# A change to a kernel

A Trainium2 kernel in raw Bass. Each change is traced through the code before it is run; then its result is given, and at the end why.

## The inputs

The reference program's inputs, by name, type and shape:

~~~text
x: float32 [64, 32, 256]
ctx_1024: float32 [64, 257, 256]
mask_Bx1xSxS2_bf0: bool [64, 1, 32, 257]
L0_xattn_q_w: float32 [256, 256]
L0_xattn_q_b: float32 [256]
L0_xattn_k_w: float32 [256, 256]
L0_xattn_k_b: float32 [256]
L0_xattn_v_w: float32 [256, 256]
L0_xattn_v_b: float32 [256]
L0_xattn_o_w: float32 [256, 256]
L0_xattn_o_b: float32 [256]
L0_attn_Wq: float32 [256, 256]
L0_attn_bq: float32 [256]
L0_attn_Wk: float32 [256, 256]
L0_attn_bk: float32 [256]
L0_attn_Wv: float32 [256, 256]
L0_attn_bv: float32 [256]
L0_attn_Wo: float32 [256, 256]
L0_attn_bo: float32 [256]
L0_ffn_weight: float8_e4m3fn [256, 256]
L0_ffn_weight_scale: float32 []
L0_ffn_bias: float32 [256]
L1_xattn_w_q: float32 [256, 256]
L1_xattn_b_q: float32 [256]
L1_xattn_w_k: float32 [256, 256]
L1_xattn_b_k: float32 [256]
L1_xattn_w_v: float32 [256, 256]
L1_xattn_b_v: float32 [256]
L1_xattn_w_o: float32 [256, 256]
L1_xattn_b_o: float32 [256]
L1_attn_gate_w1: float32 [256, 64]
L1_attn_gate_b1: float32 [64]
L1_attn_gate_w2: float32 [64, 32]
L1_attn_gate_b2: float32 [32]
L1_attn_U_w: float32 [256, 32]
L1_attn_V_w: float32 [256, 32]
L1_attn_conv_w: float32 [256, 3]
L1_attn_out_w: float32 [32, 256]
L1_attn_out_b: float32 [256]
L1_ffn_router_w: float32 [256, 8]
L1_ffn_router_b: float32 [8]
L1_ffn_sw1: float32 [256, 512]
L1_ffn_sb1: float32 [512]
L1_ffn_sw2: float32 [512, 256]
L1_ffn_sb2: float32 [256]
L1_ffn_rw1: float32 [8, 256, 512]
L1_ffn_rb1: float32 [8, 512]
L1_ffn_rw2: float32 [8, 512, 256]
L1_ffn_rb2: float32 [8, 256]
~~~

## The kernel

This version passes the check below. Parts that the changes do not touch are left out, as marked.

~~~python
from contextlib import ExitStack
import numpy as np
import concourse.bass as bass
from concourse import mybir
F32 = mybir.dt.float32
F32R = mybir.dt.float32r
BF16 = mybir.dt.bfloat16
I32 = mybir.dt.int32
U8 = mybir.dt.uint8
FP8 = mybir.dt.float8e4
ALU = mybir.AluOpType
ACT = mybir.ActivationFunctionType
AX = mybir.AxisListType
B, S, D = 64, 32, 256
SK = 257
SP = SK + SK % 2
P = 128
NT = B * S // P
BT = P // S
H, DH = 16, 16
G = H // BT
L = BT
LAST = 32 + 2 * G
KC = D // P
U = 4
R, GH = 32, 64
E, HID = 8, 512
HM = HID // P
TG = 4
TOP = 2
SLOTS = (TOP * B * S + E * (P - 1)) // P
SB = 4
EPS = 1e-5
MASKED = -1e30
CAUSAL = -1e9
def build(nc, a):
    with ExitStack() as ctx:
        def sb(name, shape, dt=F32):
            return ctx.enter_context(nc.sbuf_tensor(name, shape, dt))
        def sem(name):
            return ctx.enter_context(nc.semaphore(name))
        x1_weights = ctx.enter_context(ExitStack())
        def x1_sb(name, shape, dt=F32):
            return x1_weights.enter_context(nc.sbuf_tensor(name, shape, dt, side="right"))
        class Scratch(ExitStack):
            def __call__(self, name, shape, dt=F32):
                return self.enter_context(nc.sbuf_tensor(name, shape, dt))
        psum = ctx.enter_context(nc.psum_tensor("psum", [P, 8, 512], F32))
# ... lines 49 to 62 left out
        chain = sem("chain")
        chained = [0]
        passed = {}
        def hold(eng, semaphore, count):
            if eng not in passed:
                passed[eng] = sem(f"passed_{len(passed)}")
            eng.wait_ge(semaphore, count)
            eng.sem_inc(passed[eng], 1)
        def link(dve, ins, n=1):
            ins.then_inc(chain, 1)
            chained[0] += 1
            dve.wait_ge(chain, chained[0])
# ... lines 75 to 85 left out
        def act_sqrt(act, n):
            nc.scalar.preload_act_table(ACT.Sqrt)
            act.wait_ge(var_ready, layers.index(n) + 1)
            nc.scalar.activation(ln_tmp[:, 0, :], ln_mv[:, :, 1], ACT.Sqrt, bias=eps[:, 0:1]).then_inc(sqrt_ready, 1)
# ... lines 90 to 100 left out
        def dve_normalise(t, out):
            return nc.vector.tensor_scalar(out, x[:, t, :], ln_mv[:, t, 0:1], ln_rstd[:, bass.ds(t, 1)],
                                           ALU.subtract, ALU.mult)
        class Small:
            def __init__(self, name, cross):
                self.name, self.cross = name, cross
# ... lines 107 to 126 left out
        def bank(u, k):
            return psum[:, 2 * u + k, :]
        def steps(eng, step):
            for s in range(U):
                step(lambda d: (s - d, (s - d) % U), lambda d: s - d >= 0)
            with eng.Fori(1, NT // U) as i:
                for u in range(U):
                    step(lambda d: (U * i + u - d, (u - d) % U), lambda d: True)
            for s in range(NT, NT + U):
                step(lambda d: (s - d, (s - d) % U), lambda d: s - d < NT)
# ... lines 137 to 256 left out
        def take_heads(src, dst):
            for l in range(L):
                q = slice(S * l, S * l + S)
                v = src[q].rearrange("p k (j l d) -> p l (k j) d", l=L, d=DH)[:, l]
                ins = nc.scalar.copy(dst[q], v.rearrange("p (g b) d -> p g b d", g=G))
            return ins
        def spread_heads(copy, src, dst):
            for r in range(2):
                for rb in range(2):
                    v = src[64 * rb:64 * rb + 64, 0:D].rearrange("p (bb j r q) -> p r bb j q", bb=BT // 2, j=L // 2, r=2)[:, r]
                    w = dst[64 * r:64 * r + 64].rearrange("p j (bb rb) q -> p rb bb j q", rb=2)[:, rb]
                    ins = copy(w, v)
            return ins
# ... lines 270 to 334 left out
        def spread_keys(eng, dst, src):
            return eng.tensor_tensor(
                dst.rearrange("p b (l q) -> p b l q", l=L),
                src.rearrange("p (b q) -> p b q", b=BT).unsqueeze(2).broadcast_to([P, BT, L, S]),
                head_scale[:].unsqueeze(1).unsqueeze(3).broadcast_to([P, BT, L, S]), ALU.mult)
# ... lines 340 to 349 left out
        def row_stats(dve, t, updated, count, stats):
            hold(dve, updated, count)
            nc.vector.bn_stats(bn_out[:, t, :], x[:, t, :]).then_inc(stats, 1)
        def pool_bias(pool, norm_ready, x_biased, bias_ready, b_o):
            pool.wait_ge(bias_ready, 1)
            with pool.Fori(0, NT) as t:
                pool.wait_ge(norm_ready, t + 1)
                nc.gpsimd.tensor_tensor(x[:, t, :], x[:, t, :], b_o, ALU.add).then_inc(x_biased, 1)
# ... lines 358 to 380 left out
        ROUNDS = NT // U
# ... lines 382 to 463 left out
            def normalise(i):
                for u in range(U):
                    t = U * i + u
                    nc.scalar.activation(f8_xn[:, i % 2, u, :], x[:, t, :], ACT.Identity, bias=f8_shift[:, t:t + 1],
                                         scale=ln_rstd[:, t:t + 1]).then_inc(f8["norm_ready"], 1)
            def scale(i):
                act.wait_ge(f8["inv_ready"], i + 1)
                for u in range(U):
                    v = f8_xn[:, i % 2, u, :]
                    nc.scalar.activation(v, v, ACT.Identity, scale=f8_inv[:, u:u + 1]).then_inc(f8["scaled"], 1)
# ... lines 474 to 503 left out
        J = BT * G
# ... lines 505 to 539 left out
        def context_high(act, t, par, k):
            act.wait_ge(x1["ctx_loaded"], 16 * (t + 1))
            nc.scalar.activation(x1_cs[par][0][:, k, :], x1_ctx[:, k, :], ACT.Copy).then_inc(x1["ctx_high"], 1)
        def mask(act, t, par):
            act.wait_ge(x1["mask_loaded"], 16 * (t + 1))
            nc.scalar.activation(x1_mask[par][:, 0:SK], x1_mask8[:], ACT.Copy).then_inc(x1["mask_ready"], 1)
        def queries_high(act, t):
            nc.scalar.activation(x1_qhigh[:].rearrange("p h g c -> p g h c"),
                                 x1_qT[:, :, bass.ds(t * P, P)].rearrange("p g (h c) -> p g h c", h=2),
                                 ACT.Copy).then_inc(x1["q_high"], 1)
# ... lines 550 to 570 left out
        ORDER = [(0, "k0", 1, 0), (1, "k1", 1, 0), (2, "plT", 1, -1), (3, "v", 1, 0),
# ... lines 572 to 574 left out
        PIECES = len(ORDER)
        LEAD = 13
        HJ = J // 2
        STACK = 2 * 32 + HJ
        def kv_bank(n):
            return psum[:, n % 2, :]
        def place(kind, b=0):
            return next(n for n, (_, k, bb, _) in enumerate(ORDER) if (k, bb) == (kind, b))
        def kv_count(n, t):
            return PIECES // 2 * (t + 1) + n // 2 - (LEAD // 2 - n % 2)
        def kv_free(eng, n, t):
            eng.wait_ge(x1[f"kv{n % 2}_free"], kv_count(n, t))
        def kv_done(eng, n, t):
            eng.wait_ge(x1[f"kv{n % 2}_done"], kv_count(n, t))
        def kv_taken(eng, n, t):
            eng.wait_ge(x1[f"kv{n % 2}_free"], kv_count(n, t) + 1)
        def x1_tiles(eng, tile):
            tile(0, 0, False, True, True)
            with eng.Fori(0, (NT - 2) // 2) as i:
                for n in range(2):
                    tile(2 * i + (1 + n), (1 + n) % 2, True, True, True)
            tile(NT - 1, (NT - 1) % 2, True, True, False)
            tile(NT, NT % 2, True, False, False)
        def exact(out, pairs, first, last, **kw):
            for n, (v, w) in enumerate(pairs):
                mm = nc.tensor.matmul(out, v, w, start=(first and n == 0), stop=(last and n == len(pairs) - 1), **kw)
            return mm
        def parts(v, w):
            return ((v[0], w[0]), (v[0], w[1]), (v[1], w[0]))
# ... lines 604 to 637 left out
        def x1_no_piece(pe, n, t):
            kv_free(pe, n, t)
            pe.sem_inc(x1[f"kv{n % 2}_done"], 1)
            pe.sem_inc(x1[f"kv{n % 2}_free"], 1)
# ... lines 642 to 651 left out
            def last_key(t, h):
                kv_taken(pe, place("plT", h), t)
                nc.tensor.matmul(psum[:, 6 + h, :], x1_plT[:], x1_vlbd[:, h, :, :].rearrange("p j d -> p (j d)"),
                                 start=False, stop=True, skip_group_check=True).then_inc(x1["last_done"], 1)
# ... lines 656 to 791 left out
            def inverse(h, n):
                c = slice(h * HJ, (h + 1) * HJ)
                nc.vector.tensor_scalar(x1_void[:, c], x1_nmax[:, c], 1e10, 0.0, ALU.mult, ALU.mult)
                nc.vector.reciprocal(x1_rinv[:, c], x1_sum[:, c]).then_inc(x1["rinv_ready"], 1)
                dve.wait_ge(x1["rinv_ready"], 2 * n + 1)
                nc.vector.tensor_tensor(x1_rinv[:, c], x1_rinv[:, c], x1_void[:, c], ALU.add).then_inc(x1["rinv_ready"], 1)
            def heads(h, n):
                dve.wait_ge(x1["rinv_ready"], 2 * n + 2)
                dve.wait_ge(x1["last_done"], n + 1)
                c = slice(h * HJ, (h + 1) * HJ)
                pick_heads(psum[:, 6 + h:7 + h, :], x1_rinv[:, c], x1_o[:, c, :]).then_inc(x1["heads_ready"], 1)
# ... lines 803 to 851 left out
        def x1_context(pool, t, par):
            high, low = x1_cs[par]
            pool.wait_ge(x1["ctx_high"], KC * (t + 1))
            nc.gpsimd.tensor_tensor(low[:], x1_ctx[:], high[:].bitcast(F32), ALU.subtract).then_inc(x1["ctx_split"], 1)
        def x1_pool(pool):
            def queries(t):
                own = x1_qT[:, :, bass.ds(t * P, P)].rearrange("p g (h c) -> p g h c", h=2)
                hold(pool, x1["q_high"], t + 1)
                nc.gpsimd.tensor_tensor(x1_qlow[:].rearrange("p h g c -> p g h c"), own, x1_qhigh[:].rearrange("p h g c -> p g h c").bitcast(F32),
                                        ALU.subtract).then_inc(x1["q_low"], 1)
# ... lines 862 to 905 left out
        mx = {s: sem(f"mix1_{s}") for s in (
            "weights_loaded", "taps_ready", "bias_ready", "norm_ready", "xT_done", "xT_ready", "huv_done", "h_ready",
            "gate_done", "gate_ready", "sum_ready", "gu_ready", "glob_ready", "out_done", "x_biased", "x_updated", "stats_ready")}
        def turned(u):
            return psum[:, 5 + 2 * (u // 2), (u % 2) * D:(u % 2 + 1) * D]
        def mix_vector(dve):
# ... lines 912 to 920 left out
            def normalise(i):
                if i > 0:
                    dve.wait_ge(mx["xT_done"], U * i)
                for u in range(U):
                    dve_normalise(U * i + u, sm_xn[:, u, :]).then_inc(mx["norm_ready"], 1)
            normalise(0)
            for i in range(ROUNDS):
# ... lines 928 to 930 left out
                dve.wait_ge(mx["huv_done"], i + 1)
                dve.wait_ge(mx["h_ready"], i + 1)
                nc.vector.tensor_tensor_scan(mx_sum[on_u, :], mx_keep[on_v, :], psum[on_v, 1, :], 0.0, ALU.mult,
                                             ALU.add).then_inc(mx["sum_ready"], 1)
# ... lines 935 to 946 left out
        def mix_tensor(pe):
            pe.wait_ge(mx["weights_loaded"], 16 * 8)
            def turn(i):
                for u in range(U):
                    pe.wait_ge(mx["norm_ready"], U * i + u + 1)
                    for k in range(KC):
                        mm = nc.tensor.transpose(turned(u)[:, k * P:(k + 1) * P], sm_xn[:, u, k * P:(k + 1) * P], ident[:])
                    mm.then_inc(mx["xT_done"], 1)
            turn(0)
            pe.wait_ge(mx["taps_ready"], 3 * KC + 4)
            for i in range(ROUNDS):
                xT = mx_xT[i % 2]
                pe.wait_ge(mx["xT_ready"], U * (i + 1))
                for k in range(KC):
                    mm = nc.tensor.matmul(psum[:, 1, :], mx_w[:, k, :], xT[:, 1, k, 1:1 + U * P], start=(k == 0), stop=(k == KC - 1))
                mm.then_inc(mx["huv_done"], 1)
                for u in range(U):
                    if i > 0:
                        pe.wait_ge(mx["x_updated"], U * (i - 1) + u + 1)
                    for k in range(KC):
                        for j in range(3):
                            nc.tensor.matmul(bank(u, 0)[:, k * P:(k + 1) * P], xT[:, j, k, u * P + j:(u + 1) * P + j],
                                             mx_taps[:, k, j, :], start=(k == 0 and j == 0), stop=False, skip_group_check=True)
                    if u == 0:
                        pe.wait_ge(mx["h_ready"], i + 1)
                        nc.tensor.matmul(psum[on_u, 3, :], mx_w2[:], mx_h[:], start=True, stop=True).then_inc(mx["gate_done"], 1)
                        if i + 1 < ROUNDS:
                            turn(i + 1)
                pe.wait_ge(mx["glob_ready"], i + 1)
                for u in range(U):
                    nc.tensor.matmul(bank(u, 0)[:, 0:D], mx_glob[on_u, u * P:(u + 1) * P], mx_wo[on_u, :], start=False, stop=True,
                                     skip_group_check=True).then_inc(mx["out_done"], 1)
        def mix_scalar(act):
            act_sqrt(act, "mix1")
            nc.scalar.preload_act_table(ACT.Sigmoid)
            act.wait_ge(mx["taps_ready"], 3 * KC + 4)
            def take(i):
                for u in range(U):
                    act.wait_ge(mx["xT_done"], U * i + (u // 2 + 1) * 2)
                    for j, (s0, s1) in enumerate(((0, S - 1), (0, S), (1, S))):
                        src = turned(u).rearrange("p (k b s) -> p k b s", k=KC, b=BT)
                        dst = mx_xT[i % 2][:, j, :, 1 + u * P:1 + (u + 1) * P].rearrange("p k (b s) -> p k b s", b=BT)
                        ins = nc.scalar.activation(dst[:, :, :, s0:s1], src[:, :, :, s0:s1], ACT.Copy)
                    ins.then_inc(mx["xT_ready"], 1)
            take(0)
            for i in range(ROUNDS):
                act.wait_ge(mx["huv_done"], i + 1)
                nc.scalar.activation(mx_h[:], psum[0:GH, 1, :], ACT.Relu, bias=mx_b1[:, 0:1]).then_inc(mx["h_ready"], 1)
                act.wait_ge(mx["gate_done"], i + 1)
                nc.scalar.activation(mx_gate[on_u, :], psum[on_u, 3, :], ACT.Sigmoid, bias=mx_b2[on_u, 0:1]).then_inc(mx["gate_ready"], 1)
                if i + 1 < ROUNDS:
                    take(i + 1)
        me_ws = sb("me_ws", [P, 2, 1024])
        me_b1 = sb("me_b1", [P, HM])
        me_b2 = sb("me_b2", [P, D])
        me_rw = sb("me_rw", [P, KC, E])
        me_rb = sb("me_rb", [P, E])
        me_before = sb("me_before", [P, E, E])
        me = {s: sem(f"moe1_{s}") for s in (
            "weights_loaded", "experts_loaded", "lT_done", "lT_ready", "logits_done", "logits_read", "exp_ready", "sel_ready", "counted",
            "slots_ready", "expert_ready", "rows_written", "stored", "mixed")}
        used = {"norm_ready": "norm_ready", "xT_done": "qT_done", "xT_ready": "qT_ready", "up_done": "exponent_ready", "h_ready": "magic_ready", "down_done": "out_done", "acc_ready": "x_updated", "x_biased": "x_biased", "s_biased": "scaled", "s_h_ready": "q_ready", "s_up_done": "amax_ready", "hT_done": "added", "hT_ready": "stats_ready"}
        me.update({s: f8[was] for s, was in used.items()})
        later = {"sT_done": "xT_done", "sT_ready": "xT_ready", "y_done": "out_done", "y_ready": "x_updated"}
        me.update({s: mx[was] for s, was in later.items()})
        def ready(eng, name, n):
            eng.wait_ge(me[name], (NT if name in used or name in later else 0) + n)
        row_loaded = [sem(f"moe1_row_loaded{u}") for u in range(SB)]
        y_stored = [sem(f"moe1_y_stored{u}") for u in range(SB)]
        y_gathered = [sem(f"moe1_y_gathered{gr}") for gr in range(NT // TG)]
        me_rows = nc.dram_tensor("moe1_rows", (SLOTS * P, D), F32).ap()
        me_outs = nc.dram_tensor("moe1_outs", (SLOTS * P, D), F32).ap()
        NG = NT // TG
        PAIRS = U // 2
        def turned_tokens(i, v):
            return psum[:, PAIRS * (i % 2) + v, :]
        def logits():
            return psum[:, 7, 0:NT * E].rearrange("p (t e) -> p t e", t=NT)
        def counts(k):
            return psum[:, 6, k * NT * E:(k + 1) * NT * E]
        def moe_prep_vector(dve):
            dve.wait_ge(me["weights_loaded"], 16 * 11)
            dve_rstd(dve, "moe1")
            for t in range(NT):
                dve_normalise(t, me_xn[:, t, :]).then_inc(me["norm_ready"], 1)
        def moe_prep_tensor(pe):
            pe.wait_ge(me["weights_loaded"], 16 * 11)
            def turn(i):
                for v in range(PAIRS):
                    for n in range(2):
                        t = U * i + 2 * v + n
                        ready(pe, "norm_ready", t + 1)
                        for k in range(KC):
                            mm = nc.tensor.transpose(turned_tokens(i, v)[:, (n * KC + k) * P:(n * KC + k + 1) * P],
                                                     me_xn[:, t, k * P:(k + 1) * P], ident[:])
                    mm.then_inc(me["xT_done"], 1)
            turn(0)
            for i in range(NG):
                if i + 1 < NG:
                    turn(i + 1)
                ready(pe, "xT_ready", PAIRS * (i + 1))
                if i >= 2:
                    pe.wait_ge(me["lT_ready"], i - 1)
                for k in range(KC):
                    mm = nc.tensor.matmul(psum[0:E, 4 + i % 2, :], me_rw[:, k, :], me_xT[:, k, i * U * P:(i + 1) * U * P],
                                          start=(k == 0), stop=(k == KC - 1))
                mm.then_inc(me["lT_done"], 1)
            pe.wait_ge(me["lT_ready"], NG)
            for t in range(NT):
                mm = nc.tensor.transpose(psum[:, 7, t * E:(t + 1) * E], me_lT[:, t * P:(t + 1) * P], ident[0:E, 0:E])
            mm.then_inc(me["logits_done"], 1)
        def moe_prep_scalar(act):
            act_sqrt(act, "moe1")
            def turn(i):
                for v in range(PAIRS):
                    n = PAIRS * i + v
                    ready(act, "xT_done", n + 1)
                    nc.scalar.activation(me_xT[:, :, n * 2 * P:(n + 1) * 2 * P].rearrange("p k (u s) -> p k u s", u=2),
                                         turned_tokens(i, v).rearrange("p (u k s) -> p k u s", u=2, k=KC),
                                         ACT.Copy).then_inc(me["xT_ready"], 1)
            turn(0)
            for i in range(NG):
                if i + 1 < NG:
                    turn(i + 1)
                act.wait_ge(me["lT_done"], i + 1)
                nc.scalar.activation(me_lT[:, i * U * P:(i + 1) * U * P], psum[0:E, 4 + i % 2, :], ACT.Copy).then_inc(me["lT_ready"], 1)
            act.wait_ge(me["logits_read"], 1)
            nc.scalar.activation(me_pr[:], me_pr[:], ACT.Exp).then_inc(me["exp_ready"], 1)
        def moe_gates(dve):
            wide = [P, NT, E]
            dve.wait_ge(me["logits_done"], 1)
            link(dve, nc.vector.tensor_tensor(me_pr[:], logits(), me_rb[:].unsqueeze(1).broadcast_to(wide), ALU.add))
            link(dve, nc.vector.tensor_reduce(me_st[:], me_pr[:], AX.X, ALU.max))
            nc.vector.tensor_tensor(me_pr[:], me_pr[:], me_st[:].unsqueeze(2).broadcast_to(wide), ALU.subtract).then_inc(me["logits_read"], 1)
            dve.wait_ge(me["exp_ready"], 1)
            link(dve, nc.vector.tensor_reduce(me_st[:], me_pr[:], AX.X, ALU.add))
            link(dve, nc.vector.reciprocal(me_st[:], me_st[:]))
            link(dve, nc.vector.tensor_tensor(me_pr[:], me_pr[:], me_st[:].unsqueeze(2).broadcast_to(wide), ALU.mult))
            full = [P, NT, E, E]
            mine, other = me_pr[:].unsqueeze(3).broadcast_to(full), me_pr[:].unsqueeze(2).broadcast_to(full)
            link(dve, nc.vector.tensor_tensor(me_cmp, other, mine, ALU.is_equal))
            link(dve, nc.vector.tensor_tensor(me_cmp, me_cmp, me_before[:].unsqueeze(1).broadcast_to(full), ALU.mult))
            link(dve, nc.vector.tensor_tensor(me_cmp2, other, mine, ALU.is_gt))
            link(dve, nc.vector.tensor_tensor(me_cmp, me_cmp, me_cmp2, ALU.add))
            link(dve, nc.vector.tensor_reduce(me_rank[:], me_cmp, AX.X, ALU.add))
            nc.vector.tensor_scalar(me_sel[:].rearrange("p e t -> p t e"), me_rank[:], 2.0, None, ALU.is_lt).then_inc(me["sel_ready"], 1)
            for c in range(TOP):
                link(dve, nc.vector.tensor_scalar(me_pick[:, c], me_rank[:], float(c), None, ALU.is_equal))
        def moe_slots(dve):
            dve.wait_ge(me["counted"], 1)
            wide = [P, E, NT]
            before, count = (counts(k).rearrange("p (e t) -> p e t", e=E) for k in range(2))
            link(dve, nc.vector.tensor_tensor_scan(me_run[:].rearrange("p e t -> p (e t)"), me_keep[:], counts(1), 0.0, ALU.mult, ALU.add))
            link(dve, nc.vector.tensor_scalar(me_whole[:], me_run[:, :, NT - 1], float(P - 1), None, ALU.add))
            link(dve, nc.vector.tensor_scalar(me_whole[:], me_whole[:], B * S * TOP - P, None, ALU.bitwise_and))
            link(dve, nc.vector.tensor_copy(me_size[:], me_whole[:]))
            link(dve, nc.vector.tensor_tensor_scan(me_end[:], me_one[:], me_size[:], 0.0, ALU.mult, ALU.add))
            link(dve, nc.vector.tensor_tensor(me_size[:], me_end[:], me_size[:], ALU.subtract))
            link(dve, nc.vector.tensor_tensor(me_run[:], me_run[:], me_size[:].unsqueeze(2).broadcast_to(wide), ALU.add))
            link(dve, nc.vector.tensor_tensor(me_run[:], me_run[:], count, ALU.subtract))
            link(dve, nc.vector.tensor_tensor(me_run[:], me_run[:], before, ALU.add))
            both = [P, TOP, NT, E]
            link(dve, nc.vector.tensor_tensor(me_prod[:], me_pick[:],
                                              me_run[:].rearrange("p e t -> p t e").unsqueeze(1).broadcast_to(both), ALU.mult))
            link(dve, nc.vector.tensor_reduce(me_slot_f[:], me_prod[:], AX.X, ALU.add))
            nc.vector.tensor_copy(me_slot[:], me_slot_f[:]).then_inc(me["slots_ready"], 1)
            tiles = [1, SLOTS, E]
            link(dve, nc.vector.tensor_tensor(me_past[:], me_end[0:1].unsqueeze(1).broadcast_to(tiles),
                                              me_first[0:1].unsqueeze(2).broadcast_to(tiles), ALU.is_le))
            link(dve, nc.vector.tensor_reduce(me_owner_f[:], me_past[:], AX.X, ALU.add))
            nc.vector.tensor_scalar(me_owner[:], me_owner_f[:], float(E - 1), None, ALU.min).then_inc(me["expert_ready"], 1)
            link(dve, nc.vector.tensor_tensor(me_prod[:], me_pick[:], me_pr[:].unsqueeze(1).broadcast_to(both), ALU.mult))
            link(dve, nc.vector.tensor_reduce(me_gate[:], me_prod[:], AX.X, ALU.add))
        def shared_psum(gr, tau):
            return psum[:, 4 + tau // 2, (tau % 2) * D:(tau % 2) * D + D]
        def shared_tensor(pe, groups):
            def up(gr):
                for m in range(HM):
                    if gr > 0:
                        ready(pe, "h_ready", HM * (gr - 1) + m + 1)
                    for k in range(KC):
                        mm = nc.tensor.matmul(psum[:, m, :], me_ws[:, 0, k * HID + m * P:k * HID + (m + 1) * P],
                                              me_xT[:, k, gr * TG * P:(gr + 1) * TG * P], start=(k == 0), stop=(k == KC - 1))
                    mm.then_inc(me["up_done"], 1)
            def down(gr):
                if gr > 0:
                    ready(pe, "acc_ready", TG * gr)
                for m in range(HM):
                    ready(pe, "h_ready", HM * gr + m + 1)
                    for tau in range(TG):
                        mm = nc.tensor.matmul(shared_psum(gr, tau), me_h[:, gr % 2, m, tau * P:(tau + 1) * P],
                                              me_ws[:, 1, m * D:(m + 1) * D], start=(m == 0 and tau % 2 == 0),
                                              stop=(m == HM - 1), skip_group_check=True)
                mm.then_inc(me["down_done"], 1)
            up(groups[0])
            up(groups[1])
            for gr in groups:
                if gr == 0:
                    count_tokens(pe)
                down(gr)
                if gr + 2 in groups:
                    up(gr + 2)
        def count_tokens(pe):
            pe.wait_ge(me["sel_ready"], 1)
            for k in range(2):
                mm = nc.tensor.matmul(psum[:, 6, k * NT * E:(k + 1) * NT * E], me_count[:, k, :],
                                      me_sel[:].rearrange("p e t -> p (e t)"), start=(k == 0), stop=(k == 1), skip_group_check=True)
            mm.then_inc(me["counted"], 1)
        def shared_scalar(act, groups):
            for gr in groups:
                for m in range(HM):
                    if gr > 1:
                        ready(act, "down_done", gr - 1)
                    ready(act, "up_done", HM * gr + m + 1)
                    nc.scalar.activation(me_h[:, gr % 2, m, :], psum[:, m, :], ACT.Gelu, bias=me_b1[:, m:m + 1]).then_inc(me["h_ready"], 1)
        def shared_vector(dve, groups):
            for gr in groups:
                ready(dve, "down_done", gr + 1)
                ready(dve, "x_biased", TG * (gr + 1))
                for tau in range(TG):
                    t = TG * gr + tau
                    nc.vector.tensor_tensor(x[:, t, :], shared_psum(gr, tau), x[:, t, :], ALU.add).then_inc(me["acc_ready"], 1)
        def expert_of(eng, i):
            return eng.value_load(me_owner[0:1, i:i + 1], min_val=0, max_val=E - 1)
        def slot_tensor(pe):
            pe.wait_ge(me["expert_ready"], 1)
            pe.wait_ge(me["experts_loaded"], 16 * (E + 2))
            ready(pe, "h_ready", HM * NG)
            ready(pe, "acc_ready", NT)
            def turn(i):
                pe.wait_ge(row_loaded[i % SB], 16 * (i // SB + 1))
                if i >= 2:
                    ready(pe, "sT_ready", i - 1)
                for k in range(KC):
                    mm = nc.tensor.transpose(psum[:, 4 + i % 2, k * P:(k + 1) * P], me_row[:, i % SB, k * P:(k + 1) * P], ident[:])
                mm.then_inc(me["sT_done"], 1)
            turn(0)
            e = expert_of(pe, 0)
            for i in range(SLOTS + 1):
                if i > 0:
                    ready(pe, "s_h_ready", i)
                    if i > 2:
                        ready(pe, "hT_ready", i - 2)
                    for m in range(HM):
                        mm = nc.tensor.transpose(psum[:, 2 + (i - 1) % 2, m * P:(m + 1) * P], me_sh[:, (i - 1) % 2, m * P:(m + 1) * P], ident[:])
                    mm.then_inc(me["hT_done"], 1)
                if i < SLOTS:
                    ready(pe, "sT_ready", i + 1)
                    if i >= 2:
                        ready(pe, "s_biased", i - 1)
                    for k in range(KC):
                        w = me_w[:, bass.ds(e, 1), 0, k * HID:(k + 1) * HID].rearrange("p e c -> p (e c)")
                        mm = nc.tensor.matmul(psum[:, i % 2, :], me_sT[:, i % 2, k, :], w, start=(k == 0), stop=(k == KC - 1))
                    mm.then_inc(me["s_up_done"], 1)
                if i > 0:
                    ready(pe, "hT_ready", i)
                    if i > 2:
                        ready(pe, "y_ready", i - 2)
                    for m in range(HM):
                        w = me_w[:, bass.ds(own, 1), 1, m * D:(m + 1) * D].rearrange("p e c -> p (e c)")
                        mm = nc.tensor.matmul(psum[:, 6 + (i - 1) % 2, 0:D], me_hT[:, (i - 1) % 2, m, :], w, start=(m == 0), stop=(m == HM - 1))
                    mm.then_inc(me["y_done"], 1)
                own = e
                if i + 1 < SLOTS:
                    turn(i + 1)
                    e = expert_of(pe, i + 1)
        def slot_scalar(act):
            def turn(i):
                ready(act, "sT_done", i + 1)
                if i >= 2:
                    ready(act, "s_up_done", i - 1)
                nc.scalar.activation(me_sT[:, i % 2].rearrange("p k s -> p (k s)"), psum[:, 4 + i % 2, 0:D], ACT.Copy).then_inc(me["sT_ready"], 1)
            turn(0)
            for i in range(SLOTS):
                if i + 1 < SLOTS:
                    turn(i + 1)
                ready(act, "s_biased", i + 1)
                if i >= 2:
                    ready(act, "hT_done", i - 1)
                nc.scalar.activation(me_sh[:, i % 2, :], me_sb[:, i % 2, :], ACT.Gelu).then_inc(me["s_h_ready"], 1)
        def slot_vector(dve):
            dve.wait_ge(me["expert_ready"], 1)
            dve.wait_ge(me["experts_loaded"], 16 * (E + 2))
            e = expert_of(dve, 0)
            for i in range(SLOTS + 1):
                if i < SLOTS:
                    ready(dve, "s_up_done", i + 1)
                    if i >= 2:
                        ready(dve, "s_h_ready", i - 1)
                    b = me_eb1[:, bass.ds(e, 1), :].rearrange("p e c -> p (e c)")
                    nc.vector.tensor_tensor(me_sb[:, i % 2, :], psum[:, i % 2, :], b, ALU.add).then_inc(me["s_biased"], 1)
                if i > 0:
                    ready(dve, "y_done", i)
                    if i > SB:
                        dve.wait_ge(y_stored[(i - 1) % SB], 16 * ((i - 1) // SB))
                    b = me_eb2[:, bass.ds(own, 1), :].rearrange("p e c -> p (e c)")
                    nc.vector.tensor_tensor(me_y[:, (i - 1) % SB, :], psum[:, 6 + (i - 1) % 2, 0:D], b, ALU.add).then_inc(me["y_ready"], 1)
                own = e
                if i + 1 < SLOTS:
                    e = expert_of(dve, i + 1)
                if i < SLOTS:
                    ready(dve, "hT_done", i + 1)
                    if i >= 2:
                        ready(dve, "y_done", i - 1)
                    nc.vector.tensor_copy(me_hT[:, i % 2].rearrange("p m s -> p (m s)"), psum[:, 2 + i % 2, :]).then_inc(me["hT_ready"], 1)
        def mix_experts(dve, tokens):
            for t in tokens:
                dve.wait_ge(y_gathered[t // TG], 16 * TOP * TG)
                link(dve, nc.vector.scalar_tensor_tensor(out=x[:, t, :], in0=me_got[:, 0, t, :], scalar=me_gate[:, 0, t:t + 1], in1=x[:, t, :],
                                               op0=ALU.mult, op1=ALU.add))
                nc.vector.scalar_tensor_tensor(out=x[:, t, :], in0=me_got[:, 1, t, :], scalar=me_gate[:, 1, t:t + 1], in1=x[:, t, :],
                                               op0=ALU.mult, op1=ALU.add).then_inc(me["mixed"], 1)
        def moe_pool(pool):
            pool.wait_ge(me["weights_loaded"], 16 * 11)
            for t in range(NT):
                ready(pool, "norm_ready", t + 1)
                nc.gpsimd.tensor_tensor(x[:, t, :], x[:, t, :], me_b2[:], ALU.add).then_inc(me["x_biased"], 1)
            pool.wait_ge(me["slots_ready"], 1)
            for t in range(NT):
                for c in range(TOP):
                    nc.gpsimd.indirect_dma_start(me_rows, bass.IndirectOffsetOnAxis(me_slot[:, c, t:t + 1], 0), me_xn[:, t, :],
                                                 None).then_inc(me["rows_written"], 16)
            for u in range(SB):
                pool.wait_ge(y_stored[u], 16 * len(range(u, SLOTS, SB)))
            for t in range(NT):
                for c in range(TOP):
                    nc.gpsimd.indirect_dma_start(me_got[:, c, t, :], None, me_outs,
                                                 bass.IndirectOffsetOnAxis(me_slot[:, c, t:t + 1], 0)).then_inc(y_gathered[t // TG], 16)
        def moe_sync(sp):
            sp.wait_ge(mx["norm_ready"], 1)
            sp.wait_ge(mx["xT_done"], 1)
            sp.wait_ge(mx["xT_ready"], 1)
            sp.wait_ge(mx["x_biased"], 1)
            for dst, src in ((me_keep, "keep"), (me_one, "one"), (me_first, "first"), (me_count, "count")):
                sp.dma_start(dst[:], a[f"moe1_{src}"]).then_inc(me["weights_loaded"], 16)
            for e in range(E):
                sp.dma_start(me_w[:, e], a["moe1_w"][e]).then_inc(me["experts_loaded"], 16)
            for dst, src in ((me_eb1, "eb1"), (me_eb2, "eb2")):
                sp.dma_start(dst[:], a[f"moe1_{src}"]).then_inc(me["experts_loaded"], 16)
            sp.wait_ge(me["rows_written"], 16 * TOP * NT)
            def load(i):
                if i >= SB:
                    ready(sp, "sT_done", i - SB + 1)
                sp.dma_start(me_row[:, i % SB, :], me_rows[i * P:(i + 1) * P, :]).then_inc(row_loaded[i % SB], 16)
            for i in range(SB):
                load(i)
            for i in range(SLOTS):
                if i + SB < SLOTS:
                    load(i + SB)
                ready(sp, "y_ready", i + 1)
                sp.dma_start(me_outs[i * P:(i + 1) * P, :], me_y[:, i % SB, :]).then_inc(y_stored[i % SB], 16)
            for gr in range(NG):
                sp.wait_ge(me["mixed"], TG * (gr + 1))
                sp.dma_start(out_tiles[:, TG * gr:TG * (gr + 1), :], x[:, TG * gr:TG * (gr + 1), :]).then_inc(me["stored"], 16)
            sp.wait_ge(me["stored"], 16 * NG)
        with Scratch() as scratch:
            for c in smalls:
                c.w_qkv = scratch(f"{c.name}_w_qkv", [P, KC, 3 * D])
                c.w_o = scratch(f"{c.name}_w_o", [P, KC, D])
                c.b_qk = scratch(f"{c.name}_b_qk", [P, 2 * D])
                c.b_v = scratch(f"{c.name}_b_v", [P, KC, P])
                c.b_o = scratch(f"{c.name}_b_o", [P, D])
            sm_xT = scratch("sm_xT", [P, U, KC, P])
            sm_cT = scratch("sm_cT", [P, U, KC, P])
            sm_qk = scratch("sm_qk", [P, U, 2, D])
            sm_cosd = scratch("sm_cosd", [P, 2, D])
            sm_sind = scratch("sm_sind", [P, 2, D])
            sm_vbd = scratch("sm_vbd", [P, U, G, BT, 64])
            sm_kbd = scratch("sm_kbd", [P, U, KC, BT, P])
            sm_qT = scratch("sm_qT", [P, U, KC, P])
            sm_p = scratch("sm_p", [P, U, BT * G, S])
            sm_max = scratch("sm_max", [P, U, BT * G])
            sm_sum = scratch("sm_sum", [P, U, BT * G])
            sm_rinv = scratch("sm_rinv", [P, U, BT * G])
            sm_pT = scratch("sm_pT", [P, U, BT * G, S])
            sm_o = scratch("sm_o", [P, U, BT * G, DH])
            sm_oT = scratch("sm_oT", [P, U, KC, BT, S])
            f8_xn = scratch("f8_xn", [P, 2, U, D])
            f8_magic = scratch("f8_magic", [P, U, D])
            f8_q = scratch("f8_q", [P, U, D], BF16)
            f8_qT = scratch("f8_qT", [P, U, KC, P], BF16)
            f8_amax = scratch("f8_amax", [P, U])
            f8_scale = scratch("f8_scale", [P, U])
            f8_inv = scratch("f8_inv", [P, U])
            f8_total = scratch("f8_total", [P, 2, U])
            f8_shift = scratch("f8_shift", [P, NT])
            f8_int = scratch("f8_int", [P, KC * D], I32)
            f8_mag = scratch("f8_mag", [P, KC * D], I32)
            f8_high = scratch("f8_high", [P, KC * D])
            f8_byte = scratch("f8_byte", [P, KC * D], U8)
        with Scratch() as scratch:
            x1_xT = scratch("x1_xT", [P, KC, U * P])
            x1_qT = scratch("x1_qT", [P, G, NT * P])
            x1_mask = [scratch(f"x1_mask{n}", [P, SP], BF16) for n in range(2)]
            x1_wks = [scratch(f"x1_wk{n}", [P, KC, D], F32R) for n in ("h", "l")]
            x1_wvs = [scratch(f"x1_wv{n}", [P, KC, D], F32R) for n in ("h", "l")]
            x1_cs = [[scratch(f"x1_ctx{par}{n}", [P, KC, BT * SP + LAST], F32R) for n in ("h", "l")] for par in range(2)]
            x1_qhigh = scratch("x1_qhigh", [P, 2, G, 2 * S], F32R)
            x1_qlow = scratch("x1_qlow", [P, 2, G, 2 * S], F32R)
            x1_qh = scratch("x1_qh", [P, 2, G, 2, P], F32R)
            x1_ql = scratch("x1_ql", [P, 2, G, 2, P], F32R)
            x1_k = scratch("x1_k", [P, 2, G, SP], F32R)
            x1_v = scratch("x1_v", [P, 2, 2, D])
# ... lines 1350 to 1366 left out
            mx_gu = scratch("mx_gu", [GH + R, U * P])
            mx_glob = scratch("mx_glob", [GH + R, U * P])
        x1_weights.close()
        with Scratch() as scratch:
            me_xT = scratch("me_xT", [P, KC, NT * P])
            me_h = scratch("me_h", [P, 2, HM, TG * P])
            me_xn = scratch("me_xn", [P, NT, D])
            me_w = scratch("me_w", [P, E, 2, 1024])
            me_eb1 = scratch("me_eb1", [P, E, HID])
            me_eb2 = scratch("me_eb2", [P, E, D])
            me_count = scratch("me_count", [P, 2, P])
            me_keep = scratch("me_keep", [P, E * NT])
            me_one = scratch("me_one", [P, E])
            me_first = scratch("me_first", [P, SLOTS])
            me_pr = scratch("me_pr", [P, NT, E])
            me_st = scratch("me_st", [P, NT])
            me_rank = scratch("me_rank", [P, NT, E])
            me_sel = scratch("me_sel", [P, E, NT])
            me_pick = scratch("me_pick", [P, TOP, NT, E])
            me_prod = scratch("me_prod", [P, TOP, NT, E])
            me_run = scratch("me_run", [P, E, NT])
            me_whole = scratch("me_whole", [P, E], I32)
            me_size = scratch("me_size", [P, E])
            me_end = scratch("me_end", [P, E])
            me_slot_f = scratch("me_slot_f", [P, TOP, NT])
            me_slot = scratch("me_slot", [P, TOP, NT], mybir.dt.uint32)
            me_gate = scratch("me_gate", [P, TOP, NT])
            me_past = scratch("me_past", [1, SLOTS, E])
            me_owner_f = scratch("me_owner_f", [1, SLOTS])
            me_owner = scratch("me_owner", [1, SLOTS], I32)
            me_row = scratch("me_row", [P, SB, D])
            me_sT = scratch("me_sT", [P, 2, KC, P])
            me_sb = scratch("me_sb", [P, 2, HID])
            me_sh = scratch("me_sh", [P, 2, HID])
            me_hT = scratch("me_hT", [P, 2, HM, P])
            me_y = scratch("me_y", [P, SB, D])
            me_lT = me_h[0:E, 0].rearrange("e m s -> e (m s)")
            me_cmp, me_cmp2 = (v[:].rearrange("p a (t e f) -> p (a t) e f", e=E, f=E) for v in (me_sb, me_sh))
        with Scratch() as scratch:
            scratch("me_shared", [P, KC * NT * P + 2 * HM * TG * P])
            me_got = scratch("me_got", [P, TOP, NT, D])
        block = ctx.enter_context(nc.Block())
        @block.sync
        def _(sp):
            for i in range(NT // U):
                sp.dma_start(x[:, U * i:U * (i + 1), :], x_tiles[:, U * i:U * (i + 1), :]).then_inc(x_loaded[i], 16)
            for dst, src in ((ident, "ident"), (eps, "eps"), (head_scale, "head_scale"), (rope_cos, "rope_cos"),
                             (rope_sin, "rope_sin"), (causal, "causal"), (hide, "hide"),
                             (row_pick, "row_pick")):
                sp.dma_start(dst[:], a[src]).then_inc(consts_loaded, 16)
            sp.dma_start(f8_bits[:], a["ffn0_w"]).then_inc(f8["weights_loaded"], 16)
            sp.dma_start(f8_ws[:], a["ffn0_ws"]).then_inc(f8["weights_loaded"], 16)
            sp.dma_start(f8_bias[:], a["ffn0_bias"]).then_inc(f8["weights_loaded"], 16)
            for c in smalls:
                for w, dst in (("w_qkv", c.w_qkv), ("w_o", c.w_o), ("b_qk", c.b_qk), ("b_v", c.b_v), ("b_o", c.b_o)):
                    sp.dma_start(dst[:], a[f"{c.name}_{w}"]).then_inc(c.weights_loaded, 16)
                if c.cross:
                    for u in range(U):
                        sp.dma_start(sm_cT[:, u], a["ctx32"][u]).then_inc(c.ctx_loaded[u], 16)
                    with sp.Fori(1, NT // U) as i:
                        for u in range(U):
                            hold(sp, sm["v_done"], U * (i - 1) + u + 1)
                            sp.dma_start(sm_cT[:, u], a["ctx32"][U * i + u]).then_inc(c.ctx_loaded[u], 16)
            for dst, src in ((x1_wq, "wq"), (x1_wk, "wk"), (x1_wv, "wv"), (x1_wo, "wo"), (x1_bq, "bq"), (x1_bk, "bk"),
                             (x1_bv, "bv"), (x1_bo, "bo")):
                sp.dma_start(dst[:], a[f"xattn1_{src}"]).then_inc(x1["weights_loaded"], 16)
            for dst, src in ((mx_w[:], "w"), (mx_b1[:], "b1"), (mx_w2[:], "w2"), (mx_b2[on_u, :], "b2"), (mx_conv[:], "conv"),
                             (mx_wo[on_u, :], "wo"), (mx_bo[:], "bo"), (mx_keep[on_v, :], "keep")):
                sp.dma_start(dst, a[f"mix1_{src}"]).then_inc(mx["weights_loaded"], 16)
            for dst, src in ((me_ws, "ws"), (me_b1, "b1"), (me_b2, "b2"), (me_rw, "rw"), (me_rb, "rb"), (me_before, "before")):
                sp.dma_start(dst[:], a[f"moe1_{src}"]).then_inc(me["weights_loaded"], 16)
            sp.dma_start(me_rows.rearrange("(p n) (k c) -> p (n k) c", p=P, c=P),
                         ident[:].unsqueeze(1).broadcast_to([P, SLOTS * KC, P])).then_inc(me["weights_loaded"], 16)
            sp.dma_start(x1_ctx[:], a["ctx"][0]).then_inc(x1["ctx_loaded"], 16)
            sp.dma_start(x1_mask8[:], a["mask"][0]).then_inc(x1["mask_loaded"], 16)
            with sp.Fori(1, NT) as t:
                hold(sp, x1["ctx_split"], t)
                sp.dma_start(x1_ctx[:], a["ctx"][t]).then_inc(x1["ctx_loaded"], 16)
                hold(sp, x1["mask_ready"], 1 + t)
                sp.dma_start(x1_mask8[:], a["mask"][t]).then_inc(x1["mask_loaded"], 16)
            moe_sync(sp)
        @block.tensor
        def _(pe):
            for s in (x1["xT_done"],):
                pe.sem_inc(s, 1)
            pe.wait_ge(consts_loaded, 16 * 8)
            pe.wait_ge(consts_cast, 3)
            small_tensor(pe, small["xattn0"])
            small_tensor(pe, small["attn0"])
            ffn_tensor(pe)
            x1q_tensor(pe)
            x1_tensor(pe)
            mix_tensor(pe)
            moe_prep_tensor(pe)
            shared_tensor(pe, range(NG))
            slot_tensor(pe)
        @block.scalar
        def _(act):
            act.wait_ge(consts_loaded, 16 * 8)
            small_scalar(act, small["xattn0"])
            small_scalar(act, small["attn0"])
            ffn_scalar(act)
            x1q_scalar(act)
            x1_scalar(act)
            mix_scalar(act)
            moe_prep_scalar(act)
            nc.scalar.preload_act_table(ACT.Gelu)
            shared_scalar(act, range(NG))
            slot_scalar(act)
        @block.vector
        def _(dve):
            for s in (sm["stats_ready"],):
                dve.sem_inc(s, 1)
            for i in range(NT // U):
                dve.wait_ge(x_loaded[i], 16)
                for t in range(U * i, U * (i + 1)):
                    nc.vector.bn_stats(bn_out[:, t, :], x[:, t, :]).then_inc(x_stats, 1)
            dve.wait_ge(x_stats, NT)
            dve.wait_ge(consts_loaded, 16 * 8)
            dve_variance(dve)
            ffn_weights(dve)
            small_vector(dve, small["xattn0"])
            dve_variance(dve)
            small_vector(dve, small["attn0"])
            dve_variance(dve)
            ffn_vector(dve)
            dve_variance(dve)
            x1q_vector(dve)
            x1_vector(dve)
            dve_variance(dve)
            mix_vector(dve)
            dve_variance(dve)
            moe_prep_vector(dve)
            moe_gates(dve)
            moe_slots(dve)
            shared_vector(dve, range(NG))
            slot_vector(dve)
            mix_experts(dve, range(NT))
        @block.gpsimd
        def _(pool):
            pool.sem_inc(x1["mask_ready"], 1)
            nc.gpsimd.memset(sm_vbd[:], 0.0).then_inc(sm_zeroed, 1)
            pool.wait_ge(consts_loaded, 16 * 8)
            nc.gpsimd.tensor_copy(ident_b[:], ident[:]).then_inc(consts_cast, 1)
            nc.gpsimd.tensor_copy(causal_b[:], causal[:]).then_inc(consts_cast, 1)
            nc.gpsimd.tensor_copy(hide_b[:], hide[:]).then_inc(consts_cast, 1)
            for c in smalls:
                small_pool(pool, c)
            ffn_pool(pool)
            x1_pool_weights(pool)
            x1_context(pool, 0, 0)
            pool_bias(pool, x1["norm_ready"], x1["x_biased"], x1["bias_ready"], x1_bo[:])
            x1_pool(pool)
            pool_bias(pool, mx["norm_ready"], mx["x_biased"], mx["taps_ready"], mx_bo[:])
            moe_pool(pool)
def layout(inputs):
    f = {k: np.asarray(v) for k, v in inputs.items()}
    out = {}
    rows = lambda w: np.ascontiguousarray(w.reshape(KC, P, -1).transpose(1, 0, 2))
    wide = lambda v: np.ascontiguousarray(np.broadcast_to(v.reshape(1, -1), (P, v.size)))
    heads = lambda w, order=range(G): np.ascontiguousarray(
        w.reshape(G, 2, 2, DH, -1)[list(order)].transpose(2, 0, 3, 1, 4).reshape(P, KC, -1))
    parity = [g for r in range(2) for g in range(r, G, 2)]
    half = np.array([h * DH + d for h in range(H) for d in list(range(0, DH, 2)) + list(range(1, DH, 2))])
    out["x"] = f["x"].reshape(B * S, D)
    ctx = f["ctx_1024"].reshape(NT, BT, SK, KC, P).transpose(0, 4, 3, 1, 2)
    pairs = np.concatenate([ctx, ctx[..., 2 * SK - SP:SK]], axis=-1)
    last = np.repeat(ctx[..., SK - 1], G, axis=-1)
    last = [last[..., :2 * G]] * (32 // (2 * G)) + [last[..., 2 * G:]]
    out["ctx"] = np.concatenate([pairs.reshape(NT, P, KC, BT * SP), *last], axis=-1)
    out["ctx32"] = np.ascontiguousarray(
        ctx[..., :S].reshape(NT, P, KC, BT * S))
    out["mask"] = f["mask_Bx1xSxS2_bf0"].reshape(NT, P, SK)
    for name, q, k, v, o, perm in (
            ("xattn0", "L0_xattn_q", "L0_xattn_k", "L0_xattn_v", "L0_xattn_o", slice(None)),
            ("attn0", "q", "k", "v", "o", half)):
        if name == "xattn0":
            w = [f[f"{n}_w"].T for n in (q, k, v, o)]
            b = [f[f"{n}_b"] for n in (q, k, v, o)]
        else:
            w = [f[f"L0_attn_W{n}"] for n in (q, k, v, o)]
            b = [f[f"L0_attn_b{n}"] for n in (q, k, v, o)]
        out[f"{name}_w_qkv"] = rows(np.concatenate([w[0][:, perm], w[1][:, perm], w[2]], axis=1))
        out[f"{name}_w_o"] = heads(w[3], parity)
        out[f"{name}_b_qk"] = wide(np.concatenate([b[0][perm], b[1][perm]]))
        out[f"{name}_b_v"] = np.ascontiguousarray(np.broadcast_to(heads(b[2], parity), (P, KC, P)))
        out[f"{name}_b_o"] = wide(b[3])
    out["ffn0_w"] = rows(f["L0_ffn_weight"].view(np.uint8).T).reshape(P, KC * D)
    out["ffn0_ws"] = np.ascontiguousarray(np.broadcast_to(f["L0_ffn_weight_scale"].reshape(1, 1), (P, 1)))
    out["ffn0_bias"] = wide(f["L0_ffn_bias"])
    for n in "qkv":
        out[f"xattn1_w{n}"] = rows(f[f"L1_xattn_w_{n}"].T)
    out["xattn1_wo"] = heads(f["L1_xattn_w_o"].T)
    out["xattn1_bq"] = np.ascontiguousarray(f["L1_xattn_b_q"].reshape(KC, P).T)
    out["xattn1_bk"] = np.ascontiguousarray(f["L1_xattn_b_k"].reshape(KC, P).T)
    out["xattn1_bv"] = np.ascontiguousarray(np.broadcast_to(heads(f["L1_xattn_b_v"]), (P, KC, P)))
    out["xattn1_bo"] = wide(f["L1_xattn_b_o"])
    out["mix1_w"] = rows(np.concatenate([f["L1_attn_gate_w1"], f["L1_attn_U_w"], f["L1_attn_V_w"]], axis=1))
    out["mix1_b1"] = f["L1_attn_gate_b1"].reshape(GH, 1)
    out["mix1_w2"] = f["L1_attn_gate_w2"]
    out["mix1_b2"] = f["L1_attn_gate_b2"].reshape(R, 1)
    out["mix1_conv"] = rows(f["L1_attn_conv_w"])
    out["mix1_wo"] = f["L1_attn_out_w"]
    out["mix1_bo"] = wide(f["L1_attn_out_b"])
    w1 = np.concatenate([f["L1_ffn_rw1"], f["L1_ffn_sw1"][None]]).reshape(E + 1, KC, P, HID).transpose(0, 2, 1, 3)
    w2 = np.concatenate([f["L1_ffn_rw2"], f["L1_ffn_sw2"][None]]).reshape(E + 1, HM, P, D).transpose(0, 2, 1, 3)
    w = np.concatenate([w1.reshape(E + 1, P, 1, KC * HID), w2.reshape(E + 1, P, 1, HM * D)], axis=2)
    out["moe1_w"], out["moe1_ws"] = w[:E], w[E]
    out["moe1_b1"] = np.ascontiguousarray(f["L1_ffn_sb1"].reshape(HM, P).T)
    out["moe1_b2"] = wide(f["L1_ffn_sb2"])
    out["moe1_eb1"] = wide(f["L1_ffn_rb1"]).reshape(P, E, HID)
    out["moe1_eb2"] = wide(f["L1_ffn_rb2"]).reshape(P, E, D)
    out["moe1_rw"] = rows(f["L1_ffn_router_w"])
    out["moe1_rb"] = wide(f["L1_ffn_router_b"])
    out["moe1_keep"] = wide(np.tile((np.arange(NT) != 0).astype(np.float32), E))
    out["moe1_one"] = np.ones((P, E), np.float32)
    out["moe1_first"] = wide(P * np.arange(SLOTS, dtype=np.float32))
    out["moe1_count"] = np.stack([np.triu(np.ones((P, P), np.float32), 1), np.ones((P, P), np.float32)], axis=1)
    p = np.arange(P)
    out["ident"] = np.eye(P, dtype=np.float32)
    out["eps"] = np.full((P, 1), EPS, np.float32)
    out["head_scale"] = (((p[:, None] // DH) % L == np.arange(L)[None]) * DH ** -0.5).astype(np.float32)
    freqs = 1.0 / 10000.0 ** (np.arange(DH // 2) / (DH // 2))
    ang = (p % S)[:, None] * freqs[None]
    out["rope_cos"] = np.concatenate([np.cos(ang), np.cos(ang)], 1).astype(np.float32)
    out["rope_sin"] = np.concatenate([-np.sin(ang), np.sin(ang)], 1).astype(np.float32)
    out["causal"] = np.where(np.arange(S)[None] > (p % S)[:, None], CAUSAL, 0.0).astype(np.float32)
    own = np.where(np.eye(P) > 0, MASKED, 0.0).reshape(P, BT, 1, S)
    out["hide"] = np.broadcast_to(own, (P, BT, L, S)).astype(np.float32)
    out["row_pick"] = np.zeros((2 * 32 + 2 * G, 2 * G), np.float32)
    for row in range(3):
        out["row_pick"][32 * row:32 * row + 2 * G] = np.eye(2 * G)
# ... lines 1599 to 1602 left out
def kernel(**inputs):
# ... lines 1604 to 1608 left out
    for name, v in arrays.items():
        args[name] = nc.dram_tensor(f"in_{name}", v.shape, mybir.dt.from_np(v.dtype), kind="ExternalInput").ap()
    args["out"] = nc.dram_tensor("out_x", (B * S, D), F32, kind="ExternalOutput").ap()
# ... lines 1612 to 1615 left out
~~~

## The check

Each version is built for the chip and then run in the instruction-level simulator with its race detector on. The run must end, and the outputs must be finite and agree with the reference within bounds. A version can fail by a data race, a semaphore race, a deadlock, NaN or inf, wrong values, a read of memory that it has not written, or a refusal by the build. The simulator fills memory that was never written with NaN and refuses most reads of bytes that still belong to an earlier tile.

## Change 1, to the kernel above

~~~diff
--- before.py
+++ after.py
@@ -1138,6 +1138,9 @@
                                               me_ws[:, 1, m * D:(m + 1) * D], start=(m == 0 and tau % 2 == 0),
                                               stop=(m == HM - 1), skip_group_check=True)
                 mm.then_inc(me["down_done"], 1)
+            if groups[0] > 0:
+                ready(pe, "s_biased", SLOTS)
+                ready(pe, "y_ready", SLOTS)
             up(groups[0])
             up(groups[1])
             for gr in groups:
@@ -1171,8 +1174,8 @@
         def slot_tensor(pe):
             pe.wait_ge(me["expert_ready"], 1)
             pe.wait_ge(me["experts_loaded"], 16 * (E + 2))
-            ready(pe, "h_ready", HM * NG)
-            ready(pe, "acc_ready", NT)
+            ready(pe, "h_ready", HM * NG // 2)
+            ready(pe, "acc_ready", NT // 2)
             def turn(i):
                 pe.wait_ge(row_loaded[i % SB], 16 * (i // SB + 1))
                 if i >= 2:
@@ -1252,6 +1255,7 @@
         def mix_experts(dve, tokens):
             for t in tokens:
                 dve.wait_ge(y_gathered[t // TG], 16 * TOP * TG)
+                ready(dve, "acc_ready", t + 1)
                 link(dve, nc.vector.scalar_tensor_tensor(out=x[:, t, :], in0=me_got[:, 0, t, :], scalar=me_gate[:, 0, t:t + 1], in1=x[:, t, :],
                                                op0=ALU.mult, op1=ALU.add))
                 nc.vector.scalar_tensor_tensor(out=x[:, t, :], in0=me_got[:, 1, t, :], scalar=me_gate[:, 1, t:t + 1], in1=x[:, t, :],
@@ -1458,8 +1462,9 @@
             x1_tensor(pe)
             mix_tensor(pe)
             moe_prep_tensor(pe)
-            shared_tensor(pe, range(NG))
+            shared_tensor(pe, range(NG // 2))
             slot_tensor(pe)
+            shared_tensor(pe, range(NG // 2, NG))
         @block.scalar
         def _(act):
             act.wait_ge(consts_loaded, 16 * 8)
@@ -1471,8 +1476,9 @@
             mix_scalar(act)
             moe_prep_scalar(act)
             nc.scalar.preload_act_table(ACT.Gelu)
-            shared_scalar(act, range(NG))
+            shared_scalar(act, range(NG // 2))
             slot_scalar(act)
+            shared_scalar(act, range(NG // 2, NG))
         @block.vector
         def _(dve):
             for s in (sm["stats_ready"],):
@@ -1499,9 +1505,12 @@
             moe_prep_vector(dve)
             moe_gates(dve)
             moe_slots(dve)
-            shared_vector(dve, range(NG))
+            shared_vector(dve, range(NG // 2))
             slot_vector(dve)
-            mix_experts(dve, range(NT))
+            mix_experts(dve, range(0, NT // 2))
+            for gr in range(NG // 2, NG):
+                shared_vector(dve, [gr])
+                mix_experts(dve, range(TG * gr, TG * (gr + 1)))
         @block.gpsimd
         def _(pool):
             pool.sem_inc(x1["mask_ready"], 1)
~~~

### Trace

1. The hunks, in order.
 - `shared_tensor`: if `groups[0] > 0`, PE waits on `s_biased` and `y_ready` at SLOTS before `up`, which writes PSUM banks 0-3.
 - `slot_tensor`: the entry waits drop to `HM * NG // 2` on `h_ready` and `NT // 2` on `acc_ready`.
 - `mix_experts`: a DVE wait on `acc_ready` at t + 1 before the first read of `x[:, t, :]`.
 - PE: shared groups 0-1, then the slots, then groups 2-3.
 - ACT: the same split around `slot_scalar`.
 - DVE: shared 0-1, slots, mix of tiles 0-7, then shared and mix for group 2, then for group 3.

2. Constants. NT = 64·32/128 = 16, TG = 4, NG = 4, HM = 4, KC = 2, and SLOTS = (4096 + 1016)//128 = 39. `HM * NG // 2` parses as 16//2 = 8 and `NT // 2` is 8. `ready` adds NT to every name used here, since all of them stand in `used` or `later`. The counts below leave out that 16.

3. First shared half on PE, `range(2)`. `groups[0]` is 0, so the new waits are skipped. `up(0)` writes banks 0-3, and `up(1)` waits `h_ready` 1..4, so ACT has read bank m of group 0 first. At gr = 0 come `count_tokens` (bank 6) and `down(0)` into banks 4 and 5; `0 + 2 in groups` is false. `down(1)` waits `acc_ready` 4 and `h_ready` 5..8. ACT supplies 8 `h_ready` from `up_done` 1..8. DVE supplies 8 `acc_ready` once `down_done` reaches 1 and 2 and `x_biased` reaches 4 and 8. DVE gets there after `moe_slots`, whose `counted` comes before `down(0)`. No cycle here.

4. Is the lowered slot entry enough for PSUM? Slot banks are 0-1 for the up product, 2-3 for the transposed h, 4-5 for the transposed rows and 6-7 for y. Eight `h_ready` mean that ACT has finished with banks 0-3 for groups 0 and 1, and no group 2 `up` has been issued. Eight `acc_ready` mean DVE has read both groups from banks 4-5. Bank 6 held the counts; `expert_ready` follows the linked DVE reads of `counts(0)` and `counts(1)`. Bank 7 held the logits, read before `sel_ready`, which `count_tokens` awaited. The entry is covered.

5. Slots, trips 0, 20 and 39. At 0, `turn(0)` writes bank 4 and the up product goes to bank 0. At 20, `ready(pe, "s_biased", 19)` frees bank 0 from slot 18, `hT_ready` 18 frees bank 3 from slot 17, and `y_ready` 18 frees bank 7 from slot 17. At 39 only the transpose and y of slot 38 remain: bank 2, then bank 6. ACT and DVE enter their slot code right after their first halves, so neither side waits on a group 2 event. Loop counts are untouched.

6. Second shared half on PE. Does `up(2)` overwrite a bank still being read? Bank 0 was last written for slot 38 and bank 1 for slot 37. Their readers are the DVE adds that increment `s_biased`, and the new `ready(pe, "s_biased", SLOTS)` waits for 39. Banks 2 and 3 are read by the DVE copies, and PE at i = 39 waited `hT_ready` 39. All four banks are free. `y_ready` 39 additionally drains banks 6-7, which these groups do not write.

7. `up(2)` waits `h_ready` HM·1 + m + 1 = 5..8, already reached; `up(3)` waits 9..12, which ACT provides from `up_done` 9..12 after `slot_scalar`. `down(2)` waits `acc_ready` 8 and writes banks 4-5; the slot rows there were read by ACT, and PE waited `sT_ready` 39 at i = 38. `down(3)` waits `acc_ready` 12, which DVE reaches only after mixing tiles 0-7. Could that close a cycle?

8. DVE before group 2 waits on `y_gathered[0]` and `y_gathered[1]` at 128 each. Pool issues those gathers after all `y_stored` counts; SP stores after `y_ready` 1..39, which `slot_vector` has given. None of these waits needs groups 2 or 3. Meanwhile `down(2)` needs only `acc_ready` 8 and `h_ready` 9..12. Then `shared_vector(dve, [2])` sees `down_done` 3 and increments `acc_ready` to 12, which releases `down(3)`; group 3 follows with `down_done` 4. Acyclic.

9. ACT and `me_h`. Group 2 writes `me_h[:, 0]`, last read by `down(0)`; `ready(act, "down_done", 1)` covers it. Group 3 writes `me_h[:, 1]` after `down_done` 2. During the slots nothing else writes `me_h`: `me_cmp` and `me_cmp2` alias `me_sb` and `me_sh`, while the `me_lT` alias was read earlier. Slot code uses Gelu and Copy; the Trainium skill's ScalarE page puts copy in every set, and the compiler back end places a load before an activation that needs one. The late Gelu is safe.

10. Now `me_got`. The late groups run while gathers write it, so does it cover `me_xT` or `me_h`? The second Scratch begins with `me_shared` of KC·NT·P + 2·HM·TG·P = 4096 + 4096 floats. `me_xT` is 2·2048 = 4096 and `me_h` is 2·4·512 = 4096, both first in the preceding Scratch. So `me_got` (2·16·256 = 8192 floats) starts at `me_xn` (4096) and ends 4096 floats into `me_w` (16384). `me_xT`, `me_h` and the outer `me_ws` stay outside it. The last `me_w` reads are the slot matmuls, ordered through `y_done`, `y_ready`, `y_stored` and the Pool waits. `me_xT` was fully written, with `xT_ready` 8 waited in `moe_prep_tensor`.

11. DVE read after write on x. For tile 8, `shared_vector` writes `x[:, 8, :]` and `mix_experts` reads it soon afterwards. The Trainium skill's VectorE page warns that the drain does not make a same-engine read after write safe. Tile t's add is increment t + 1 of `acc_ready`: groups 0, 1, 2, 3 run in that order on one strict-FIFO queue, so `ready(dve, "acc_ready", t + 1)` waits for exactly that write. Tile 15 waits for 16. The second mixing instruction follows `link`. Pool's bias on x is covered by `x_biased` 12 and 16.

12. Output. `mixed` still rises in tile order, 2-step tiles each giving one increment; SP waits 4, 8, 12, 16 and stores disjoint tile ranges. The early stores of tiles 0-7 overlap DVE writes to tiles 8-15 only, which are different bytes. `me_gate` is produced under `link` before all of it.

13. Semaphore ownership: `acc_ready`, `s_biased`, `y_ready` and `hT_ready` rise only from DVE here, `h_ready` and `sT_ready` only from ACT, `up_done` and `down_done` only from PE. No wait can be met by another engine's increment. Earlier phases' totals (`ffn_*`, `mix_vector`) are partly left out, and the change leaves their base of NT as it was. The new waits name existing semaphores, and no operand takes a new form.

14. Weighing. No fault was found. The riskiest new access is `up(2)` into banks 0-3 straight after the slots, closed by `ready(pe, "s_biased", SLOTS)` together with the slot loop's own `ready(pe, "hT_ready", i)`; next is the x read in `mix_experts`, closed by `ready(dve, "acc_ready", t + 1)`. The late reads of `me_xT` and `me_h` are kept apart from the gathers by `me_shared`. The forecast is a pass.

Verdict before the run: it passes the check (chance of passing: 92 in 100).

### Result

The version passed the check. It also gave the right result on a Trainium2 chip.

## Why change 1 passed

A near version failed with a data race:

~~~text
RaceCondition: Single-core race (core 0)
READ(x) without proper synchronization with prior op WRITE(x) which is DVE instruction #2114, but this READ is only synchronized with DVE instructions through #2112.
Prior Instruction I-10748 : DVE TensorTensor wait:S[ffn0_x_biased]>=28 out=[dt.float32@x_set+2048:[[4096, 128], [1, 256]]] in=[dt.float32@psum_set+2048:[[4096, 128], [1, 256]], dt.float32@x_set+2048:[[4096, 128], [1, 256]]] op=AluOpType.add  update:S[ffn0_x_updated]++1
[cut]
~~~

From that version to this one:

~~~diff
--- before.py
+++ after.py
@@ -1256,4 +1256,5 @@
             for t in tokens:
                 dve.wait_ge(y_gathered[t // TG], 16 * TOP * TG)
+                ready(dve, "acc_ready", t + 1)
                 link(dve, nc.vector.scalar_tensor_tensor(out=x[:, t, :], in0=me_got[:, 0, t, :], scalar=me_gate[:, 0, t:t + 1], in1=x[:, t, :],
                                                op0=ALU.mult, op1=ALU.add))
~~~

The place most likely to break is DVE's late turn: `shared_vector(dve, [gr])` adds into `x[:, t, :]`, and `mix_experts` reads the same tile a few instructions later on the same queue. The waits behind the `y_gathered` gathers are all met by work ahead of that add, so it says nothing about that add. The VectorE skill page supplies the rule: the drain does not make a same-engine read-after-write safe; a semaphore wait does.

`ready(dve, "acc_ready", t + 1)` is that wait: the adds increment `acc_ready` once per tile, in tile order.

The near version lacks only this line. Its message names the earlier write: a TensorTensor add at `x_set+2048`, which is tile 8 (8·256), with `ffn0_x_biased`>=28, which is 16 + 12, group 2. It updates `ffn0_x_updated`, the semaphore behind `acc_ready`. The read was synchronized only through #2112, not #2114. The reader is cut from the message; it is likely tile 8's first `scalar_tensor_tensor`.

In the kernel before the change every add preceded `slot_vector`. There PE's `ready(pe, "acc_ready", NT)`, followed by DVE's `ready(dve, "s_up_done", i + 1)`, ordered the adds before the mixing.

For PSUM, `ready(pe, "s_biased", SLOTS)` and the slot loop's `hT_ready` wait free banks 0-3 before `up(2)`. The near version on a chip: not run.

The trace in hindsight. The forecast was right. Step 11 decided it: it matched the read of x after the group's add with the `acc_ready` wait, the line whose absence raced. Step 14 ranked that access second, behind the PSUM banks.

Step 12 is false in "overlap DVE writes to tiles 8-15 only". SP stores tiles 0-3 once `mixed` reaches 4, while DVE may still be mixing tiles 4-7; the bytes still differ, so its conclusion stands.

Step 10 left out the `me_xn` rows under `me_got`; SP's wait on `rows_written` before the row loads orders those scatter reads.

The base of 16 rested on partly left-out phases; the message's 28 shows only the threshold that `ready` computes, not the count that those phases left, so it is the pass that speaks for the base. The pass settles the doubted cycle of step 7 in the simulator, and the chip gave the right result.

To carry over. When a change moves a VectorE write next to a VectorE read of the same tile, check that a wait or an explicit drain that covers that write stands between them, because queue order does not cover it, and a wait on another engine does only if that engine's own waits follow the write.
